# A change to a kernel

A Trainium2 kernel in Tile for eight cores. Each change is traced through the code before it is run; then its result is given, and at the end why.

## The inputs

From the reference program:

~~~python
kernel_name = 'mk_xattn_ffn_d2_seqx_r4_2d5f15'
~~~

The reference program's inputs, by name, type and shape, before any split over the cores:

~~~text
x: bfloat16 [8, 112, 1024]
ctx_4096: bfloat16 [8, 375, 1024]
mask_BxSxS2_ff0: bfloat16 [8, 112, 375]
L0_xattn_Wq: bfloat16 [1024, 1024]
L0_xattn_bq: bfloat16 [1024]
L0_xattn_Wk: bfloat16 [1024, 1024]
L0_xattn_bk: bfloat16 [1024]
L0_ffn_A: bfloat16 [4, 16, 1024]
L0_ffn_B: bfloat16 [4, 1024, 16]
L0_ffn_Wr: bfloat16 [4, 1024]
L1_xattn_wq: bfloat16 [1024, 4096]
L1_xattn_wk: bfloat16 [1024, 1024]
L1_xattn_wv: bfloat16 [1024, 1024]
L1_xattn_wo: bfloat16 [4096, 1024]
L1_ffn_route_w: bfloat16 [8, 1024]
L1_ffn_A: bfloat16 [8, 16, 1024]
L1_ffn_Bw: bfloat16 [8, 1024, 16]
~~~

## The kernel

This version passes the check below.

~~~python
import ml_dtypes
import numpy as np
import concourse.bass as bass
from concourse import mybir
from concourse.libnrt import PhysicalAddress, get_dma_mask_from_physical, logical_to_physical_core_id
F32 = mybir.dt.float32
BF16 = mybir.dt.bfloat16
ACT = mybir.ActivationFunctionType
ALU = mybir.AluOpType
AX = mybir.AxisListType
T = 112
S = 375
PC = 125
NC = 3
D = 1024
KD = 8
HQ = 32
HKV = 8
DK = 128
EPS = 1e-5
NEG = -3.0e38
def input_shard_spec():
    allc = ("core_a", "core_b", "hbm")
    return {
        "x": (allc, None, None),
        "ctx_4096": (allc, None, None),
        "mask_BxSxS2_ff0": (allc, None, None),
        "L0_xattn_Wq": (None, ("core_a", "core_b")),
        "L0_xattn_Wk": (None, "hbm"),
    }
def _rope_tables():
    inv = 1.0 / 10000.0 ** (np.arange(0, DK, 2, dtype=np.float32) / DK)
    ang = np.arange(S, dtype=np.float32)[None, :] * inv[:, None]
    cos = np.concatenate([np.cos(ang), np.cos(ang)], axis=0)
    sin = np.concatenate([-np.sin(ang), np.sin(ang)], axis=0)
    return cos.astype(ml_dtypes.bfloat16), sin.astype(ml_dtypes.bfloat16)
def kernel(tc, ins, outs):
    nc = tc.nc
    out = outs[0]
    cos_np, sin_np = _rope_tables()
    consts_d = nc.inline_tensor(np.concatenate([np.eye(128).astype(ml_dtypes.bfloat16), cos_np, sin_np], axis=1), name="consts_c")
    import contextlib
    with contextlib.ExitStack() as es:
        const = es.enter_context(tc.sbuf_pool(name="const", bufs=1))
        wpool = es.enter_context(tc.sbuf_pool(name="wpool", bufs=1))
        work = es.enter_context(tc.sbuf_pool(name="work", bufs=1))
        rot_ = es.enter_context(tc.sbuf_pool(name="rot", bufs=2))
        small = es.enter_context(tc.sbuf_pool(name="small", bufs=4))
        es.enter_context(tc.manual_schedule(engines={mybir.EngineType.PE, mybir.EngineType.SP}))
        psum = es.enter_context(tc.psum_pool(name="psum", bufs=1))
        def ps(tag, bufs, shape=None, dtype=F32):
            return psum.tile(shape or [128, 512], dtype, name=tag, tag=tag, bufs=bufs)
        nc.scalar.preload_act_table_set("natural_log_exp_and_others")
        consts = const.tile([128, 128 + 2 * S], BF16, name="consts")
        nc.scalar.dma_start(out=consts[:], in_=consts_d[:, :])
        ident, cos, sin = consts[:, 0:128], consts[:, 128:128 + S], consts[:, 128 + S:]
        ctx = const.tile([PC, NC, D], BF16, name="ctx")
        cin = ins["ctx_4096"][0].rearrange("(c p) d -> p c d", p=PC)
        for c in range(NC):
            nc.sync.dma_start(out=ctx[:, c, :], in_=cin[:, c, :])
        xs = const.tile([T, D], BF16, name="xs")
        wk_in = ins["L1_xattn_wk"][:, :].rearrange("(k p) n -> p k n", p=128)
        wv_in = ins["L1_xattn_wv"][:, :].rearrange("(k p) n -> p k n", p=128)
        wq_in = ins["L1_xattn_wq"][:, :].rearrange("(k p) n -> p k n", p=128)
        wo_in = ins["L1_xattn_wo"][:, :].rearrange("(h p) n -> p h n", p=128)
        wk0_in = ins["L0_xattn_Wk"][:, :].rearrange("(k p) n -> p k n", p=128)
        def wtile():
            return wpool.tile([128, KD, 512], BF16, name="w", tag="w", bufs=10)
        wk_t = [wtile(), wtile()]
        nc.sync.dma_start(out=wk_t[0][:, :, 0:256], in_=wk_in[:, :, 0:256])
        nc.sync.dma_start(out=xs[:], in_=ins["x"][0])
        wq0 = wpool.tile([128, KD, 256], BF16, name="wq0")
        nc.sync.dma_start(out=wq0[:], in_=ins["L0_xattn_Wq"][:, :].rearrange("(k p) n -> p k n", p=128))
        wk0 = wtile()
        for h in range(2):
            nc.sync.dma_start(out=wk0[:, :, h * 256:(h + 1) * 256], in_=wk0_in[:, :, h * 256:(h + 1) * 256])
        bqr = const.tile([KD, 128], BF16, name="bqr")
        nc.sync.dma_start(out=bqr[:], in_=ins["L0_xattn_bq"][:].rearrange("(k p) -> k p", p=128))
        nc.sync.dma_start(out=wk_t[0][:, :, 256:512], in_=wk_in[:, :, 256:512])
        nc.sync.dma_start(out=wk_t[1][:], in_=wk_in[:, :, 512:1024])
        ar0 = const.tile([68, D], BF16, name="ar0")
        nc.sync.dma_start(out=ar0[0:64, :], in_=ins["L0_ffn_A"][:, :, :].rearrange("e r f -> (e r) f"))
        nc.sync.dma_start(out=ar0[64:68, :], in_=ins["L0_ffn_Wr"][:, :])
        ones = const.tile([128, 128], BF16, name="ones")
        nc.vector.memset(ones[:], 1.0)
        inv_d = const.tile([128, 128], BF16, name="inv_d")
        nc.vector.memset(inv_d[:], 1.0 / D)
        def rsqrt(a):
            nc.scalar.activation(out=a, in_=a, func=ACT.Ln)
            nc.scalar.activation(out=a, in_=a, func=ACT.Exp, scale=-0.5)
        def ln_stats(src):
            st = small.tile([T, 2, nc.vector.BN_STATS_DIM], F32, name="st", tag="st")
            for h in range(2):
                nc.vector.bn_stats(out=st[:, h, :], in_=src[:, h * 512:(h + 1) * 512])
            mv = small.tile([T, 2], F32, name="mv", tag="mv")
            nc.vector.bn_aggr(out=mv[:], in_=st[:])
            rs = small.tile([T, 1], F32, name="rs", tag="rs")
            nc.vector.tensor_scalar(out=rs[:], in0=mv[:, 1:2], scalar1=EPS, scalar2=None, op0=ALU.add)
            rsqrt(rs[:])
            ln = rot_.tile([T, D], BF16, name="ln", tag="ln")
            for h in range(2):
                nc.vector.tensor_scalar(out=ln[:, h * 512:(h + 1) * 512], in0=src[:, h * 512:(h + 1) * 512],
                                        scalar1=mv[:, 0:1], scalar2=rs[:, 0:1], op0=ALU.subtract, op1=ALU.mult)
            return ln
        def ln_T(ln, tag):
            lt = work.tile([128, KD, T], BF16, name=tag)
            tp = ps("tp", 2, [128, KD, 128], BF16)
            for h in range(2):
                for k in range(h * 4, h * 4 + 4):
                    nc.tensor.transpose(tp[:, k, 0:T], ln[:, k * 128:(k + 1) * 128], ident[0:T, 0:T])
            nc.vector.tensor_copy(out=lt[:, 0:4, :], in_=tp[:, 0:4, 0:T])
            nc.scalar.copy(out=lt[:, 4:8, :], in_=tp[:, 4:8, 0:T])
            return lt
        def rope(dst, src, width, tab, cs, sn, eng):
            rt = rot_.tile([128, 512], BF16, name="rt", tag="rt")
            nc.scalar.copy(out=rt[0:64, 0:width], in_=src[64:128, 0:width])
            nc.scalar.copy(out=rt[64:128, 0:width], in_=src[0:64, 0:width])
            nc.vector.tensor_tensor(out=dst, in0=tab(src[:, 0:width], None), in1=tab(None, cs), op=ALU.mult)
            t2 = rot_.tile([128, 512], BF16, name="t2", tag="t2")
            eng.tensor_tensor(out=tab(t2[:, 0:width], None), in0=tab(rt[:, 0:width], None), in1=tab(None, sn), op=ALU.mult)
            nc.vector.tensor_tensor(out=dst, in0=dst, in1=tab(t2[:, 0:width], None), op=ALU.add)
        def warm(n):
            p = ps("s", 2)
            for _ in range(n):
                nc.tensor.matmul(p[:, 0:128], ones[:], ones[:], start=True, stop=True)
        warm(28)
        ct = const.tile([128, KD, S], BF16, name="ct")
        for c in range(NC):
            tp = ps("tp", 2, [128, KD, 128], BF16)
            for k in range(KD):
                nc.tensor.transpose(tp[:, k, 0:PC], ctx[:, c, k * 128:(k + 1) * 128], ident[0:PC, 0:PC])
            nc.scalar.copy(out=ct[:, 0:4, c * PC:(c + 1) * PC], in_=tp[:, 0:4, 0:PC])
            nc.vector.tensor_copy(out=ct[:, 4:8, c * PC:(c + 1) * PC], in_=tp[:, 4:8, 0:PC])
        ln = ln_stats(xs)
        warm(16)
        kT = [const.tile([128, S], BF16, name=f"kT{g}") for g in range(HKV)]
        def k_proj(g):
            p = ps("proj", 2)
            for k in range(KD):
                nc.tensor.matmul(p[:, 0:S], wk_t[g // 4][:, k, (g % 4) * 128:(g % 4 + 1) * 128], ct[:, k, :], start=k == 0, stop=k == KD - 1)
            rope(kT[g][:], p, S, lambda a, t: a if t is None else t, cos, sin, nc.vector)
        k_proj(0)
        k_proj(1)
        lt0 = ln_T(ln, "lt0")
        NM = 2 * 512 + 4
        msl = work.tile([128, NM], BF16, name="msl")
        tp = ps("tp", 2, [128, KD, 128], BF16)
        nc.tensor.transpose(tp[:, 0, 0:KD], bqr[:], ident[0:KD, 0:KD])
        bq = const.tile([128, KD], BF16, name="bq")
        nc.vector.tensor_copy(out=bq[:], in_=tp[:, 0, 0:KD])
        pm = [ps("proj", 2), ps("proj", 2)]
        def m_block(h, kk):
            for k in range(KD):
                nc.tensor.matmul(pm[kk][:, h * 256:(h + 1) * 256], wq0[:, k, kk * 128:(kk + 1) * 128],
                                 wk0[:, k, h * 256:(h + 1) * 256], start=k == 0, stop=k == KD - 1)
        m_block(0, 0)
        m_block(0, 1)
        m_block(1, 0)
        nc.scalar.copy(out=msl[:, 0:512], in_=pm[0][:])
        pb = ps("s", 2)
        for j in range(4):
            for k in range(KD):
                nc.tensor.matmul(pb[:, j:j + 1], wk0[:, k, j * 128:(j + 1) * 128], bq[:, k:k + 1], start=k == 0, stop=k == KD - 1)
        nc.vector.tensor_copy(out=msl[:, 1024:1028], in_=pb[:, 0:4])
        m_block(1, 1)
        nc.scalar.copy(out=msl[:, 512:768], in_=pm[1][:, 0:256])
        nc.vector.tensor_copy(out=msl[:, 768:1024], in_=pm[1][:, 256:512])
        mall = work.tile([128, 8, NM], BF16, name="mall", tag="big")
        with tc.collective(replica_groups=[list(range(8))], shared_outs=[mall[:]], sems=1) as cc:
            (recv,) = cc.sems
            inc = cc.remote_dma_broadcast_einops(mall[:], msl[:], remote_sem=recv, repeat="R p f -> S p R f")
            cc.wait_inc(recv, inc, acquire=[mall[:]])
        every = [work.tile([T, 7, 512], BF16, name=f"every{h}") for h in range(2)]
        mine = [work.tile([T, 512], BF16, name=f"mine{h}") for h in range(2)]
        wv_t = [wtile(), wtile()]
        nc.vector.tensor_copy(out=wv_t[0][0:1, 0, 0:1], in_=msl[0:1, 1023:1024])
        nc.sync.dma_start(out=wv_t[0][:, :, 0:256], in_=wv_in[:, :, 0:256])
        nc.sync.dma_start(out=wv_t[0][:, :, 256:512], in_=wv_in[:, :, 256:512])
        b0 = const.tile([128, 4, 8, 16], BF16, name="b0")
        nc.sync.dma_start(out=b0[:], in_=ins["L0_ffn_B"][:, :, :].rearrange("e (p j) r -> p e j r", p=128))
        nc.sync.dma_start(out=wv_t[1][:], in_=wv_in[:, :, 512:1024])
        mask = const.tile([T, S], BF16, name="mask")
        nc.sync.dma_start(out=mask[:], in_=ins["mask_BxSxS2_ff0"][0])
        a1 = const.tile([128, D], BF16, name="a1")
        rw1 = const.tile([8, D], BF16, name="rw1")
        b1 = const.tile([128, 8, 8, 16], BF16, name="b1")
        wq_t, wo_t = [], []
        def load_wq(g):
            t = wtile()
            nc.sync.dma_start(out=t[:], in_=wq_in[:, :, g * 512:(g + 1) * 512])
            wq_t.append(t)
        def load_wo(g):
            t = wtile()[:].rearrange("p (h a) n -> p h (a n)", a=2)
            nc.sync.dma_start(out=t, in_=wo_in[:, g * 4:(g + 1) * 4, :])
            wo_t.append(t)
        load_wq(0); load_wq(1)
        nc.sync.dma_start(out=a1[:], in_=ins["L1_ffn_A"][:, :, :].rearrange("e r f -> (e r) f"))
        nc.sync.dma_start(out=rw1[:], in_=ins["L1_ffn_route_w"][:, :])
        load_wq(2)
        nc.sync.dma_start(out=b1[:], in_=ins["L1_ffn_Bw"][:, :, :].rearrange("e (p j) r -> p e j r", p=128))
        for g in range(3, HKV):
            load_wo(g - 3); load_wq(g)
        for g in range(HKV - 3, HKV):
            load_wo(g)
        for g in range(2, HKV):
            k_proj(g)
        at0 = const.tile([128, KD, 69], BF16, name="at0")
        tp = ps("tp", 2, [128, KD, 128], BF16)
        for k in range(KD):
            nc.tensor.transpose(tp[:, k, 0:68], ar0[:, k * 128:(k + 1) * 128], ident[0:68, 0:68])
        nc.scalar.copy(out=at0[:, :, 0:68], in_=tp[:, :, 0:68])
        nc.vector.memset(at0[:, :, 68:69], 1.0 / D)
        b0p = const.tile([128, 8, 64], BF16, name="b0p")
        nc.gpsimd.tensor_copy(out=b0p[:].rearrange("p j (e r) -> p e j r", e=4), in_=b0[:])
        bt0 = const.tile([64, 128, KD], BF16, name="bt0")
        bt0f = bt0[:].rearrange("e p j -> e (p j)")
        b1p = const.tile([128, 8, 128], BF16, name="b1p")
        nc.gpsimd.tensor_copy(out=b1p[:].rearrange("p j (e r) -> p e j r", e=8), in_=b1[:])
        bt1 = const.tile([128, 128, KD], BF16, name="bt1")
        bt1f = bt1[:].rearrange("e p j -> e (p j)")
        def bt0_T():
            tp = ps("tp", 2, [128, KD, 128], BF16)
            for j in range(8):
                nc.tensor.transpose(tp[0:64, j, :], b0p[:, j, :], ident)
            nc.scalar.mul(out=bt0[:].rearrange("e p j -> e j p"), in_=tp[0:64, :, :], mul=4.0)
        vv = const.tile([PC, NC, D], BF16, name="vv")
        fill = []
        def v_half(h, c, part, box):
            def go():
                if part == 0:
                    box.append(ps("proj", 2))
                p = box[0]
                for k in range(part * 4, part * 4 + 4):
                    nc.tensor.matmul(p[0:PC, :], ct[:, k, c * PC:(c + 1) * PC], wv_t[h][:, k, :], start=k == 0, stop=k == KD - 1)
                if part == 1:
                    nc.scalar.copy(out=vv[:, c, h * 512:(h + 1) * 512], in_=p[0:PC, :])
            return go
        for h in range(2):
            for c in range(NC):
                box = []
                fill += [v_half(h, c, 0, box), v_half(h, c, 1, box)]
        def filler(n):
            for _ in range(n):
                if fill:
                    fill.pop(0)()
        qb = work.tile([128, KD], F32, name="qb")
        for h in range(2):
            nc.vector.tensor_copy(out=qb[:, h * 4:(h + 1) * 4], in_=mall[:, h, 1024:1028])
        q0T = work.tile([128, KD, T], BF16, name="q0T")
        for j in range(KD):
            p = ps("s", 2)
            for k in range(KD):
                col = (k % 2) * 512 + (j % 4) * 128
                nc.tensor.matmul(p[:, 0:T], mall[:, (k // 2) * 2 + j // 4, col:col + 128], lt0[:, k, :],
                                 start=k == 0, stop=k == KD - 1)
            if j % 2:
                nc.vector.tensor_scalar(out=q0T[:, j, :], in0=p[:, 0:T], scalar1=qb[:, j:j + 1], scalar2=None, op0=ALU.add)
            else:
                nc.scalar.activation(out=q0T[:, j, :], in_=p[:, 0:T], func=ACT.Identity, bias=qb[:, j:j + 1])
        accs = [ps("acc", 2, [128, 4, T]), ps("acc", 2, [128, 4, T])]
        for k in range(KD):
            nc.tensor.matmul(accs[k // 4][:, k % 4, :], xs[:, k * 128:(k + 1) * 128], ident[0:T, 0:T], start=k % 4 == 0, stop=False)
        p = ps("s", 2)
        for j in range(KD):
            nc.tensor.matmul(p[0:T, 0:S], q0T[:, j, :], ct[:, j, :], start=j == 0, stop=j == KD - 1)
        nm = small.tile([T, 1], F32, name="nm", tag="nm")
        nc.vector.tensor_reduce(out=nm[:], in_=p[0:T, 0:S], axis=AX.X, op=ALU.max, negate=True)
        sc0 = 1.0 / 32.0
        nc.vector.tensor_scalar(out=nm[:], in0=nm[:], scalar1=sc0, scalar2=None, op0=ALU.mult)
        pr = rot_.tile([T, S], BF16, name="pr", tag="pr", bufs=8)
        sm = small.tile([T, 1], F32, name="sm", tag="sm", bufs=8)
        nc.scalar.activation(out=pr[:], in_=p[0:T, 0:S], func=ACT.Exp, bias=nm[:, 0:1], scale=sc0, accum_out=sm[:])
        rc = small.tile([T, 1], F32, name="rc", tag="rc", bufs=8)
        nc.vector.reciprocal(out=rc[:], in_=sm[:])
        nc.vector.tensor_scalar(out=pr[:], in0=pr[:], scalar1=rc[:, 0:1], scalar2=None, op0=ALU.mult)
        filler(2)
        tp = ps("tp", 2, [128, KD, 128], BF16)
        for c in range(NC):
            nc.tensor.transpose(tp[0:PC, c, 0:T], pr[:, c * PC:(c + 1) * PC], ident[0:T, 0:T])
        prT = work.tile([PC, NC, T], BF16, name="prT")
        nc.vector.tensor_copy(out=prT[:], in_=tp[0:PC, 0:NC, 0:T])
        bt0_T()
        for k in range(KD):
            for c in range(NC):
                nc.tensor.matmul(accs[k // 4][:, k % 4, :], ctx[:, c, k * 128:(k + 1) * 128], prT[:, c, :], start=False, stop=c == NC - 1 and k % 4 == 3)
        def evac_sq(tag):
            xT = work.tile([128, KD, T], BF16, name="xT" + tag, tag="xT")
            sq = work.tile([128, KD, T], BF16, name="sq" + tag, tag="sq")
            for b in range(2):
                nc.vector.tensor_copy(out=xT[:, b * 4:(b + 1) * 4, :], in_=accs[b][:])
                nc.scalar.activation(out=sq[:, b * 4:(b + 1) * 4, :], in_=accs[b][:], func=ACT.Square)
            return xT, sq
        csn0 = const.tile([T, 68], F32, name="csn0")
        xT, sq = evac_sq("a")
        filler(1)
        p = ps("s", 2)
        for k in range(KD):
            nc.tensor.matmul(p[0:T, 0:68], ones[:, 0:T], at0[:, k, 0:68], start=k == 0, stop=k == KD - 1)
        nc.scalar.mul(out=csn0[:], in_=p[0:T, 0:68], mul=-1.0)
        p = ps("s", 2)
        p2 = ps("s", 2)
        for b in range(2):
            for k in range(b * 4, b * 4 + 4):
                nc.tensor.matmul(p[0:T, 0:69], xT[:, k, :], at0[:, k, :], start=k == 0, stop=k == KD - 1)
            for k in range(b * 4, b * 4 + 4):
                nc.tensor.matmul(p2[0:T, 0:1], sq[:, k, :], inv_d[:, 0:1], start=k == 0, stop=k == KD - 1)
        mn = work.tile([T, 1], F32, name="mn")
        nc.vector.tensor_copy(out=mn[:], in_=p[0:T, 68:69])
        rs = work.tile([T, 1], F32, name="rs0")
        nc.vector.scalar_tensor_tensor(out=rs[:], in0=mn[:], scalar=mn[:, 0:1], in1=p2[0:T, 0:1], op0=ALU.mult, op1=ALU.subtract)
        nc.vector.tensor_scalar(out=rs[:], in0=rs[:], scalar1=-1.0, scalar2=EPS, op0=ALU.mult, op1=ALU.add)
        rsqrt(rs[:])
        lg = work.tile([T, 8], F32, name="lg")
        nc.vector.memset(lg[:], NEG)
        nc.vector.scalar_tensor_tensor(out=lg[:, 0:4], in0=csn0[:, 64:68], scalar=mn[:, 0:1], in1=p[0:T, 64:68], op0=ALU.mult, op1=ALU.add)
        top = work.tile([T, 8], F32, name="top")
        nc.vector.max(out=top[:], in_=lg[:])
        mu0 = work.tile([T, 64], F32, name="mu0")
        nc.vector.scalar_tensor_tensor(out=mu0[:], in0=csn0[:, 0:64], scalar=mn[:, 0:1], in1=p[0:T, 0:64], op0=ALU.mult, op1=ALU.add)
        ntop = work.tile([T, 1], F32, name="ntop")
        nc.vector.tensor_scalar(out=ntop[:], in0=top[:, 0:1], scalar1=rs[:, 0:1], scalar2=-1.0, op0=ALU.mult, op1=ALU.mult)
        ge = work.tile([T, 4], F32, name="ge")
        nc.scalar.activation(out=ge[:], in_=lg[:, 0:4], func=ACT.Exp, bias=ntop[:, 0:1], scale=rs[:, 0:1])
        gs = work.tile([T, 1], F32, name="gs")
        gate = work.tile([T, 4], F32, name="gate")
        nc.vector.scalar_tensor_tensor(out=gate[:], in0=lg[:, 0:4], scalar=top[:, 1:2], in1=ge[:],
                                       op0=ALU.is_ge, op1=ALU.mult, accum_out=gs[:])
        nc.vector.reciprocal(out=gs[:], in_=gs[:])
        nc.vector.tensor_scalar(out=gate[:], in0=gate[:], scalar1=gs[:, 0:1], scalar2=rs[:, 0:1], op0=ALU.mult, op1=ALU.mult)
        gm = work.tile([T, 4, 16], BF16, name="gm")
        nc.vector.tensor_tensor(out=gm[:], in0=mu0[:].rearrange("t (e r) -> t e r", r=16),
                                in1=gate[:].unsqueeze(2).to_broadcast([T, 4, 16]), op=ALU.mult)
        filler(2)
        tp = ps("tp", 2, [128, KD, 128], BF16)
        nc.tensor.transpose(tp[0:64, 0, 0:T], gm[:].rearrange("t e r -> t (e r)"), ident[0:T, 0:T])
        gmT = work.tile([64, T], BF16, name="gmT")
        nc.vector.tensor_copy(out=gmT[:], in_=tp[0:64, 0, 0:T])
        for k in range(KD):
            nc.tensor.matmul(accs[k // 4][:, k % 4, :], bt0f[:, k * 128:(k + 1) * 128], gmT[:], start=False, stop=k % 4 == 3, skip_group_check=True)
        xT, sq = evac_sq("b")
        filler(1)
        p = ps("s", 2)
        for k in range(KD):
            nc.tensor.matmul(p[:, 0:T], inv_d[:], xT[:, k, :], start=k == 0, stop=k == KD - 1)
        mnb = work.tile([128, T], F32, name="mnb")
        nc.scalar.copy(out=mnb[:], in_=p[:, 0:T])
        p2 = ps("s", 2)
        for k in range(KD):
            nc.tensor.matmul(p2[:, 0:T], inv_d[:], sq[:, k, :], start=k == 0, stop=k == KD - 1)
        lt2 = work.tile([128, KD, T], BF16, name="lt2")
        for b in range(2):
            nc.vector.tensor_tensor(out=lt2[:, b * 4:(b + 1) * 4, :], in0=accs[b][:], in1=mnb[:].unsqueeze(1).to_broadcast([128, 4, T]), op=ALU.subtract)
        m2 = work.tile([128, T], F32, name="m2")
        nc.scalar.activation(out=m2[:], in_=mnb[:], func=ACT.Square)
        rsb = work.tile([128, T], F32, name="rsb")
        nc.vector.scalar_tensor_tensor(out=rsb[:], in0=p2[:, 0:T], scalar=EPS, in1=m2[:], op0=ALU.add, op1=ALU.subtract)
        rsqrt(rsb[:])
        cosq = work.tile([128, T], BF16, name="cosq")
        nc.vector.tensor_tensor(out=cosq[:], in0=cos[:, 0:T], in1=rsb[:], op=ALU.mult)
        sinq = work.tile([128, T], BF16, name="sinq")
        nc.vector.tensor_tensor(out=sinq[:], in0=sin[:, 0:T], in1=rsb[:], op=ALU.mult)
        filler(2)
        msk = const.tile([T, S], F32, name="msk")
        nc.gpsimd.tensor_scalar(out=msk[:], in0=mask[:], scalar1=float(np.sqrt(DK)), scalar2=None, op0=ALU.mult)
        isq = float(1.0 / np.sqrt(DK))
        def tab(a, t):
            if t is None:
                return a.rearrange("p (h t) -> p h t", h=4)
            return t[:, 0:T].unsqueeze(1).to_broadcast([128, 4, T])
        qT, oT = {}, {}
        def q_parts(g):
            box = []
            def part(i):
                def go():
                    if i == 0:
                        box.append(ps("proj", 2))
                    p = box[0]
                    for k in range(KD):
                        nc.tensor.matmul(p[:, i * T:(i + 1) * T], wq_t[g][:, k, i * 128:(i + 1) * 128], lt2[:, k, :],
                                         start=k == 0, stop=k == KD - 1)
                    if i == 3:
                        qT[g] = rot_.tile([128, 4, T], BF16, name="qT", tag="qT", bufs=3)
                        rope(qT[g][:], p, 4 * T, tab, cosq, sinq, nc.gpsimd)
                return go
            return [part(i) for i in range(4)]
        def wo_mm(g, i, k, last=False):
            nc.tensor.matmul(accs[k // 4][:, k % 4, :], wo_t[g][:, i, k * 128:(k + 1) * 128], oT[g][:, i * T:(i + 1) * T],
                             start=False, stop=last, skip_group_check=True)
        def wo_parts(g):
            return [lambda i=i: [wo_mm(g, i, k) for k in range(KD)] for i in range(4)]
        for f in q_parts(0) + q_parts(1):
            f()
        at1 = const.tile([128, KD, 137], BF16, name="at1")
        csn = const.tile([T, 136], F32, name="csn")
        def at1_T():
            tp = ps("tp", 2, [128, KD, 128], BF16)
            for k in range(KD):
                nc.tensor.transpose(tp[:, k, :], a1[:, k * 128:(k + 1) * 128], ident)
            nc.scalar.copy(out=at1[:, :, 0:128], in_=tp[:])
        def rw1_T():
            tp = ps("tp", 2, [128, KD, 128], BF16)
            for k in range(KD):
                nc.tensor.transpose(tp[:, k, 0:8], rw1[:, k * 128:(k + 1) * 128], ident[0:8, 0:8])
            nc.scalar.copy(out=at1[:, :, 128:136], in_=tp[:, :, 0:8])
            nc.vector.memset(at1[:, :, 136:137], 1.0 / D)
        def bt1_T():
            tp = ps("tp", 2, [128, KD, 128], BF16)
            for j in range(8):
                nc.tensor.transpose(tp[:, j, :], b1p[:, j, :], ident)
            nc.scalar.copy(out=bt1[:].rearrange("e p j -> e j p"), in_=tp[:])
        def colsum():
            p = ps("s", 2)
            for k in range(KD):
                nc.tensor.matmul(p[0:T, 0:136], ones[:, 0:T], at1[:, k, 0:136], start=k == 0, stop=k == KD - 1)
            nc.scalar.mul(out=csn[:], in_=p[0:T, 0:136], mul=-1.0)
        prs, pT, box_o = {}, {}, {}
        def s_head(g, i):
            s = ps("s", 2)
            nc.tensor.matmul(s[0:T, 0:S], qT[g][:, i, :], kT[g][:], start=True, stop=True)
            nmx = small.tile([T, 1], F32, name="nmx", tag="nmx", bufs=8)
            nc.vector.tensor_tensor_reduce(out=s[0:T, 0:S], in0=s[0:T, 0:S], in1=msk[:], scale=-isq, scalar=3.0e38,
                                           op0=ALU.add, op1=ALU.min, accum_out=nmx[:])
            pr = rot_.tile([T, S], BF16, name="pr", tag="pr", bufs=8)
            sm = small.tile([T, 1], F32, name="sm", tag="sm", bufs=8)
            nc.scalar.activation(out=pr[:], in_=s[0:T, 0:S], func=ACT.Exp, bias=nmx[:, 0:1], scale=-1.0, accum_out=sm[:])
            rc = small.tile([T, 1], F32, name="rc", tag="rc", bufs=8)
            nc.vector.reciprocal(out=rc[:], in_=sm[:])
            nc.vector.tensor_scalar(out=pr[:], in0=pr[:], scalar1=rc[:, 0:1], scalar2=None, op0=ALU.mult)
            prs[g, i] = pr
        def t_chunk(g, c):
            if c == 0:
                pT[g] = rot_.tile([PC, NC, 4 * T], BF16, name="pT", tag="pT")
            tp = ps("tp", 2, [128, 1024], BF16)
            for i in range(4):
                nc.tensor.transpose(tp[0:PC, i * T:(i + 1) * T], prs[g, i][:, c * PC:(c + 1) * PC], ident[0:T, 0:T])
            if c == 1:
                nc.vector.tensor_copy(out=pT[g][:, c, :], in_=tp[0:PC, 0:4 * T])
            else:
                nc.scalar.copy(out=pT[g][:, c, :], in_=tp[0:PC, 0:4 * T])
        def av(g):
            o = ps("proj", 2)
            for c in range(NC):
                nc.tensor.matmul(o[:, 0:4 * T], vv[:, c, g * 128:(g + 1) * 128], pT[g][:, c, :], start=c == 0, stop=c == NC - 1)
            oT[g] = rot_.tile([128, 4 * T], BF16, name="oT", tag="oT", bufs=3)
            nc.scalar.copy(out=oT[g][:], in_=o[:, 0:4 * T])
        extra = [at1_T, rw1_T, bt1_T, colsum]
        for g in range(HKV):
            qp = q_parts(g + 2) if g + 2 < HKV else []
            wp = wo_parts(g - 2) if g >= 2 else []
            for i in range(4):
                s_head(g, i)
                if g:
                    if i == 1:
                        t_chunk(g - 1, 0); t_chunk(g - 1, 1)
                    elif i == 2:
                        t_chunk(g - 1, 2)
                    elif i == 3:
                        av(g - 1)
                else:
                    filler(1)
                if qp:
                    qp[i]()
                if wp:
                    wp[i]()
                elif g == 1:
                    extra[i]()
        g = HKV - 1
        for f in wo_parts(g - 1):
            f()
        for c in range(NC):
            t_chunk(g, c)
        av(g)
        for b in range(2):
            for i in range(4):
                for k in range(b * 4, b * 4 + 4):
                    wo_mm(g, i, k, last=i == 3 and k % 4 == 3)
        x3T, sq = evac_sq("c")
        p = ps("s", 2)
        p2 = ps("s", 2)
        for b in range(2):
            for k in range(b * 4, b * 4 + 4):
                nc.tensor.matmul(p[0:T, 0:137], x3T[:, k, :], at1[:, k, :], start=k == 0, stop=k == KD - 1)
            for k in range(b * 4, b * 4 + 4):
                nc.tensor.matmul(p2[0:T, 0:1], sq[:, k, :], inv_d[:, 0:1], start=k == 0, stop=k == KD - 1)
        st2 = work.tile([T, 1], F32, name="st2")
        nc.vector.tensor_copy(out=st2[:], in_=p[0:T, 136:137])
        mu = work.tile([T, 136], F32, name="mu")
        nc.vector.scalar_tensor_tensor(out=mu[:], in0=csn[:], scalar=st2[:, 0:1], in1=p[0:T, 0:136], op0=ALU.mult, op1=ALU.add)
        top1 = work.tile([T, 1], F32, name="top1")
        nc.vector.tensor_reduce(out=top1[:], in_=mu[:, 128:136], axis=AX.X, op=ALU.max)
        nv = work.tile([T, 1], F32, name="nv")
        nc.vector.scalar_tensor_tensor(out=nv[:], in0=st2[:], scalar=st2[:, 0:1], in1=p2[0:T, 0:1], op0=ALU.mult, op1=ALU.subtract)
        nc.vector.tensor_scalar(out=nv[:], in0=nv[:], scalar1=-1.0, scalar2=EPS, op0=ALU.mult, op1=ALU.add)
        nc.vector.reciprocal(out=nv[:], in_=nv[:])
        gate1 = work.tile([T, 8], F32, name="gate1")
        nc.vector.scalar_tensor_tensor(out=gate1[:], in0=mu[:, 128:136], scalar=top1[:, 0:1], in1=mu[:, 128:136], op0=ALU.is_ge, op1=ALU.mult)
        gm1 = work.tile([T, 8, 16], BF16, name="gm1")
        nc.vector.scalar_tensor_tensor(out=gm1[:], in0=mu[:, 0:128].rearrange("t (e r) -> t e r", r=16), scalar=nv[:, 0:1],
                                       in1=gate1[:].unsqueeze(2).to_broadcast([T, 8, 16]), op0=ALU.mult, op1=ALU.mult)
        y = [ps("proj", 2), ps("proj", 2)]
        for k in range(KD):
            nc.tensor.matmul(y[k // 4][0:T, (k % 4) * 128:(k % 4 + 1) * 128], x3T[:, k, :], ident, start=k % 4 == 0, stop=False)
        tp = ps("tp", 2, [128, KD, 128], BF16)
        nc.tensor.transpose(tp[:, 0, 0:T], gm1[:].rearrange("t e r -> t (e r)"), ident[0:T, 0:T])
        gmT1 = work.tile([128, T], BF16, name="gmT1")
        nc.vector.tensor_copy(out=gmT1[:], in_=tp[:, 0, 0:T])
        with tc.collective(replica_groups=[list(range(8))], shared_outs=[e[:] for e in every], sems=2) as cc:
            for h in range(2):
                nc.tensor.matmul(y[h][0:T, :], gmT1[:], bt1f[:, h * 512:(h + 1) * 512], start=False, stop=True)
                if h:
                    nc.scalar.copy(out=mine[h][:], in_=y[h][0:T, :])
                else:
                    nc.vector.tensor_copy(out=mine[h][:], in_=y[h][0:T, :])
            for arm in tc.SwitchCoreId([mybir.EngineType.Pool, mybir.EngineType.SP], n=256):
                rank = arm.logical % 8
                root = logical_to_physical_core_id(arm.logical - rank, arm.node_id_4, trn_type="TRN2")
                pa = PhysicalAddress.from_phys(root)
                masks = [get_dma_mask_from_physical(logical_to_physical_core_id(arm.logical - rank + r, arm.node_id_4, trn_type="TRN2"), root)
                         for r in range(8)]
                if rank == 0:
                    cc.wait_entry_barrier(synchronizes=[e[:] for e in every])
                    for h in range(2):
                        cc.wait_inc(cc.sems[h], sum(bin(m).count("1") for m in masks[1:]), acquire=[every[h][:]])
                    for h in range(2):
                        nc.sync.dma_start(out=out[0, :, h * 512:(h + 1) * 512], in_=mine[h][:])
                        nc.sync.dma_start(out=out[1:8, :, h * 512:(h + 1) * 512].rearrange("b t d -> t b d"), in_=every[h][:])
                else:
                    for h in range(2):
                        cc.remote_dma(every[h][:, rank - 1, :], mine[h][:], remote_sem=cc.sems[h],
                                      pid=pa.pnc, routing_id=pa.rid, dma_engine_mask=masks[rank])
~~~

## The check

Each version is built for the chip and then run in the instruction-level simulator with its race detector on. The run must end, and the outputs must be finite and agree with the reference within bounds. A version can fail by a data race, a semaphore race, a deadlock, NaN or inf, wrong values, a read of memory that it has not written, or a refusal by the build. The simulator fills memory that was never written with NaN and refuses most reads of bytes that still belong to an earlier tile. Tile gives a tile its slot at its first write; tiles of one tag take their slots in the order in which the code first writes them, while other ready work may be reordered; a deadlock over slots is found when the kernel is built. The race detector takes semaphore waits and drains, with what follows from them, as order. Queue order serves between TensorE's matmuls and transposes, except in the row-tile case below; on another engine it does not order a compute instruction's write after an earlier compute instruction's read, whatever the distance. It also counts as data races, when nothing orders them, two engines on one PSUM bank and 32-partition quadrant, reads included; two matmuls from different row tiles of one tiling mode into one bank and quadrant; and two Pool instructions in which different Q7 cores both read or both write the same 16 partitions, the cores being counted from each operand's start partition. A wait on an engine's compute instruction covers its earlier compute instructions. Most reads of SBUF or PSUM bytes last written under another tensor's name are refused, padding included.

## Change 1, to the kernel above

~~~diff
--- before.py
+++ after.py
@@ -81,6 +81,14 @@
         ar0 = const.tile([68, D], BF16, name="ar0")
         nc.sync.dma_start(out=ar0[0:64, :], in_=ins["L0_ffn_A"][:, :, :].rearrange("e r f -> (e r) f"))
         nc.sync.dma_start(out=ar0[64:68, :], in_=ins["L0_ffn_Wr"][:, :])
+        b0 = const.tile([128, 4, 8, 16], BF16, name="b0")
+        nc.sync.dma_start(out=b0[:], in_=ins["L0_ffn_B"][:, :, :].rearrange("e (p j) r -> p e j r", p=128))
+        a1 = const.tile([128, D], BF16, name="a1")
+        nc.sync.dma_start(out=a1[:], in_=ins["L1_ffn_A"][:, :, :].rearrange("e r f -> (e r) f"))
+        rw1 = const.tile([8, D], BF16, name="rw1")
+        nc.sync.dma_start(out=rw1[:], in_=ins["L1_ffn_route_w"][:, :])
+        b1 = const.tile([128, 8, 8, 16], BF16, name="b1")
+        nc.sync.dma_start(out=b1[:], in_=ins["L1_ffn_Bw"][:, :, :].rearrange("e (p j) r -> p e j r", p=128))
         ones = const.tile([128, 128], BF16, name="ones")
         nc.vector.memset(ones[:], 1.0)
         inv_d = const.tile([128, 128], BF16, name="inv_d")
@@ -108,8 +116,7 @@
             for h in range(2):
                 for k in range(h * 4, h * 4 + 4):
                     nc.tensor.transpose(tp[:, k, 0:T], ln[:, k * 128:(k + 1) * 128], ident[0:T, 0:T])
-            nc.vector.tensor_copy(out=lt[:, 0:4, :], in_=tp[:, 0:4, 0:T])
-            nc.scalar.copy(out=lt[:, 4:8, :], in_=tp[:, 4:8, 0:T])
+            nc.vector.tensor_copy(out=lt[:], in_=tp[:, :, 0:T])
             return lt
         def rope(dst, src, width, tab, cs, sn, eng):
             rt = rot_.tile([128, 512], BF16, name="rt", tag="rt")
@@ -129,8 +136,10 @@
             tp = ps("tp", 2, [128, KD, 128], BF16)
             for k in range(KD):
                 nc.tensor.transpose(tp[:, k, 0:PC], ctx[:, c, k * 128:(k + 1) * 128], ident[0:PC, 0:PC])
-            nc.scalar.copy(out=ct[:, 0:4, c * PC:(c + 1) * PC], in_=tp[:, 0:4, 0:PC])
-            nc.vector.tensor_copy(out=ct[:, 4:8, c * PC:(c + 1) * PC], in_=tp[:, 4:8, 0:PC])
+            if c == 1:
+                nc.vector.tensor_copy(out=ct[:, :, c * PC:(c + 1) * PC], in_=tp[:, :, 0:PC])
+            else:
+                nc.scalar.copy(out=ct[:, :, c * PC:(c + 1) * PC], in_=tp[:, :, 0:PC])
         ln = ln_stats(xs)
         warm(16)
         kT = [const.tile([128, S], BF16, name=f"kT{g}") for g in range(HKV)]
@@ -141,20 +150,20 @@
             rope(kT[g][:], p, S, lambda a, t: a if t is None else t, cos, sin, nc.vector)
         k_proj(0)
         k_proj(1)
-        lt0 = ln_T(ln, "lt0")
         NM = 2 * 512 + 4
         msl = work.tile([128, NM], BF16, name="msl")
+        pm = [ps("proj", 2), ps("proj", 2)]
+        def m_block(h, kk):
+            for k in range(KD):
+                nc.tensor.matmul(pm[kk][:, h * 256:(h + 1) * 256], wq0[:, k, kk * 128:(kk + 1) * 128],
+                                 wk0[:, k, h * 256:(h + 1) * 256], start=k == 0, stop=k == KD - 1)
+        m_block(0, 0)
+        m_block(0, 1)
+        lt0 = ln_T(ln, "lt0")
         tp = ps("tp", 2, [128, KD, 128], BF16)
         nc.tensor.transpose(tp[:, 0, 0:KD], bqr[:], ident[0:KD, 0:KD])
         bq = const.tile([128, KD], BF16, name="bq")
         nc.vector.tensor_copy(out=bq[:], in_=tp[:, 0, 0:KD])
-        pm = [ps("proj", 2), ps("proj", 2)]
-        def m_block(h, kk):
-            for k in range(KD):
-                nc.tensor.matmul(pm[kk][:, h * 256:(h + 1) * 256], wq0[:, k, kk * 128:(kk + 1) * 128],
-                                 wk0[:, k, h * 256:(h + 1) * 256], start=k == 0, stop=k == KD - 1)
-        m_block(0, 0)
-        m_block(0, 1)
         m_block(1, 0)
         nc.scalar.copy(out=msl[:, 0:512], in_=pm[0][:])
         pb = ps("s", 2)
@@ -163,27 +172,21 @@
                 nc.tensor.matmul(pb[:, j:j + 1], wk0[:, k, j * 128:(j + 1) * 128], bq[:, k:k + 1], start=k == 0, stop=k == KD - 1)
         nc.vector.tensor_copy(out=msl[:, 1024:1028], in_=pb[:, 0:4])
         m_block(1, 1)
-        nc.scalar.copy(out=msl[:, 512:768], in_=pm[1][:, 0:256])
-        nc.vector.tensor_copy(out=msl[:, 768:1024], in_=pm[1][:, 256:512])
+        nc.scalar.copy(out=msl[:, 512:1024], in_=pm[1][:])
         mall = work.tile([128, 8, NM], BF16, name="mall", tag="big")
         with tc.collective(replica_groups=[list(range(8))], shared_outs=[mall[:]], sems=1) as cc:
             (recv,) = cc.sems
             inc = cc.remote_dma_broadcast_einops(mall[:], msl[:], remote_sem=recv, repeat="R p f -> S p R f")
             cc.wait_inc(recv, inc, acquire=[mall[:]])
-        every = [work.tile([T, 7, 512], BF16, name=f"every{h}") for h in range(2)]
-        mine = [work.tile([T, 512], BF16, name=f"mine{h}") for h in range(2)]
+        every = [work.tile([T, 7, 256], BF16, name=f"every{h}") for h in range(4)]
+        mine = [work.tile([T, 256], BF16, name=f"mine{h}") for h in range(4)]
         wv_t = [wtile(), wtile()]
         nc.vector.tensor_copy(out=wv_t[0][0:1, 0, 0:1], in_=msl[0:1, 1023:1024])
         nc.sync.dma_start(out=wv_t[0][:, :, 0:256], in_=wv_in[:, :, 0:256])
         nc.sync.dma_start(out=wv_t[0][:, :, 256:512], in_=wv_in[:, :, 256:512])
-        b0 = const.tile([128, 4, 8, 16], BF16, name="b0")
-        nc.sync.dma_start(out=b0[:], in_=ins["L0_ffn_B"][:, :, :].rearrange("e (p j) r -> p e j r", p=128))
         nc.sync.dma_start(out=wv_t[1][:], in_=wv_in[:, :, 512:1024])
         mask = const.tile([T, S], BF16, name="mask")
         nc.sync.dma_start(out=mask[:], in_=ins["mask_BxSxS2_ff0"][0])
-        a1 = const.tile([128, D], BF16, name="a1")
-        rw1 = const.tile([8, D], BF16, name="rw1")
-        b1 = const.tile([128, 8, 8, 16], BF16, name="b1")
         wq_t, wo_t = [], []
         def load_wq(g):
             t = wtile()
@@ -193,16 +196,12 @@
             t = wtile()[:].rearrange("p (h a) n -> p h (a n)", a=2)
             nc.sync.dma_start(out=t, in_=wo_in[:, g * 4:(g + 1) * 4, :])
             wo_t.append(t)
-        load_wq(0); load_wq(1)
-        nc.sync.dma_start(out=a1[:], in_=ins["L1_ffn_A"][:, :, :].rearrange("e r f -> (e r) f"))
-        nc.sync.dma_start(out=rw1[:], in_=ins["L1_ffn_route_w"][:, :])
-        load_wq(2)
-        nc.sync.dma_start(out=b1[:], in_=ins["L1_ffn_Bw"][:, :, :].rearrange("e (p j) r -> p e j r", p=128))
+        load_wq(0); load_wq(1); load_wq(2)
         for g in range(3, HKV):
             load_wo(g - 3); load_wq(g)
         for g in range(HKV - 3, HKV):
             load_wo(g)
-        for g in range(2, HKV):
+        for g in range(2, 6):
             k_proj(g)
         at0 = const.tile([128, KD, 69], BF16, name="at0")
         tp = ps("tp", 2, [128, KD, 128], BF16)
@@ -223,6 +222,39 @@
             for j in range(8):
                 nc.tensor.transpose(tp[0:64, j, :], b0p[:, j, :], ident)
             nc.scalar.mul(out=bt0[:].rearrange("e p j -> e j p"), in_=tp[0:64, :, :], mul=4.0)
+        at1 = const.tile([128, KD, 137], BF16, name="at1")
+        csn = const.tile([T, 136], F32, name="csn")
+        def at1_T():
+            tp = ps("tp", 2, [128, KD, 128], BF16)
+            for k in range(KD):
+                nc.tensor.transpose(tp[:, k, :], a1[:, k * 128:(k + 1) * 128], ident)
+            nc.scalar.copy(out=at1[:, :, 0:128], in_=tp[:])
+        def rw1_T():
+            tp = ps("tp", 2, [128, KD, 128], BF16)
+            for k in range(KD):
+                nc.tensor.transpose(tp[:, k, 0:8], rw1[:, k * 128:(k + 1) * 128], ident[0:8, 0:8])
+            nc.scalar.copy(out=at1[:, :, 128:136], in_=tp[:, :, 0:8])
+            nc.vector.memset(at1[:, :, 136:137], 1.0 / D)
+        def bt1_T():
+            tp = ps("tp", 2, [128, KD, 128], BF16)
+            for j in range(8):
+                nc.tensor.transpose(tp[:, j, :], b1p[:, j, :], ident)
+            nc.scalar.copy(out=bt1[:].rearrange("e p j -> e j p"), in_=tp[:])
+        def colsum():
+            p = ps("s", 2)
+            for k in range(KD):
+                nc.tensor.matmul(p[0:T, 0:136], ones[:, 0:T], at1[:, k, 0:136], start=k == 0, stop=k == KD - 1)
+            nc.scalar.mul(out=csn[:], in_=p[0:T, 0:136], mul=-1.0)
+        at1_T()
+        rw1_T()
+        bt0_T()
+        bt1_T()
+        colsum()
+        csn0 = const.tile([T, 68], F32, name="csn0")
+        p = ps("s", 2)
+        for k in range(KD):
+            nc.tensor.matmul(p[0:T, 0:68], ones[:, 0:T], at0[:, k, 0:68], start=k == 0, stop=k == KD - 1)
+        nc.scalar.mul(out=csn0[:], in_=p[0:T, 0:68], mul=-1.0)
         vv = const.tile([PC, NC, D], BF16, name="vv")
         fill = []
         def v_half(h, c, part, box):
@@ -245,18 +277,15 @@
                     fill.pop(0)()
         qb = work.tile([128, KD], F32, name="qb")
         for h in range(2):
-            nc.vector.tensor_copy(out=qb[:, h * 4:(h + 1) * 4], in_=mall[:, h, 1024:1028])
+            nc.gpsimd.tensor_copy(out=qb[:, h * 4:(h + 1) * 4], in_=mall[:, h, 1024:1028])
         q0T = work.tile([128, KD, T], BF16, name="q0T")
-        for j in range(KD):
-            p = ps("s", 2)
-            for k in range(KD):
-                col = (k % 2) * 512 + (j % 4) * 128
-                nc.tensor.matmul(p[:, 0:T], mall[:, (k // 2) * 2 + j // 4, col:col + 128], lt0[:, k, :],
-                                 start=k == 0, stop=k == KD - 1)
-            if j % 2:
-                nc.vector.tensor_scalar(out=q0T[:, j, :], in0=p[:, 0:T], scalar1=qb[:, j:j + 1], scalar2=None, op0=ALU.add)
-            else:
-                nc.scalar.activation(out=q0T[:, j, :], in_=p[:, 0:T], func=ACT.Identity, bias=qb[:, j:j + 1])
+        for h in range(2):
+            p = ps("s", 2, [128, 4, T])
+            for j in range(4):
+                for k in range(KD):
+                    col = (k % 2) * 512 + j * 128
+                    nc.tensor.matmul(p[:, j, :], mall[:, (k // 2) * 2 + h, col:col + 128], lt0[:, k, :], start=k == 0, stop=k == KD - 1)
+            nc.vector.tensor_tensor(out=q0T[:, h * 4:(h + 1) * 4, :], in0=p[:], in1=qb[:, h * 4:(h + 1) * 4].unsqueeze(2).to_broadcast([128, 4, T]), op=ALU.add)
         accs = [ps("acc", 2, [128, 4, T]), ps("acc", 2, [128, 4, T])]
         for k in range(KD):
             nc.tensor.matmul(accs[k // 4][:, k % 4, :], xs[:, k * 128:(k + 1) * 128], ident[0:T, 0:T], start=k % 4 == 0, stop=False)
@@ -279,7 +308,7 @@
             nc.tensor.transpose(tp[0:PC, c, 0:T], pr[:, c * PC:(c + 1) * PC], ident[0:T, 0:T])
         prT = work.tile([PC, NC, T], BF16, name="prT")
         nc.vector.tensor_copy(out=prT[:], in_=tp[0:PC, 0:NC, 0:T])
-        bt0_T()
+        filler(1)
         for k in range(KD):
             for c in range(NC):
                 nc.tensor.matmul(accs[k // 4][:, k % 4, :], ctx[:, c, k * 128:(k + 1) * 128], prT[:, c, :], start=False, stop=c == NC - 1 and k % 4 == 3)
@@ -290,13 +319,8 @@
                 nc.vector.tensor_copy(out=xT[:, b * 4:(b + 1) * 4, :], in_=accs[b][:])
                 nc.scalar.activation(out=sq[:, b * 4:(b + 1) * 4, :], in_=accs[b][:], func=ACT.Square)
             return xT, sq
-        csn0 = const.tile([T, 68], F32, name="csn0")
         xT, sq = evac_sq("a")
         filler(1)
-        p = ps("s", 2)
-        for k in range(KD):
-            nc.tensor.matmul(p[0:T, 0:68], ones[:, 0:T], at0[:, k, 0:68], start=k == 0, stop=k == KD - 1)
-        nc.scalar.mul(out=csn0[:], in_=p[0:T, 0:68], mul=-1.0)
         p = ps("s", 2)
         p2 = ps("s", 2)
         for b in range(2):
@@ -330,7 +354,7 @@
         gm = work.tile([T, 4, 16], BF16, name="gm")
         nc.vector.tensor_tensor(out=gm[:], in0=mu0[:].rearrange("t (e r) -> t e r", r=16),
                                 in1=gate[:].unsqueeze(2).to_broadcast([T, 4, 16]), op=ALU.mult)
-        filler(2)
+        filler(3)
         tp = ps("tp", 2, [128, KD, 128], BF16)
         nc.tensor.transpose(tp[0:64, 0, 0:T], gm[:].rearrange("t e r -> t (e r)"), ident[0:T, 0:T])
         gmT = work.tile([64, T], BF16, name="gmT")
@@ -380,7 +404,7 @@
                                          start=k == 0, stop=k == KD - 1)
                     if i == 3:
                         qT[g] = rot_.tile([128, 4, T], BF16, name="qT", tag="qT", bufs=3)
-                        rope(qT[g][:], p, 4 * T, tab, cosq, sinq, nc.gpsimd)
+                        rope(qT[g][:], p, 4 * T, tab, cosq, sinq, nc.gpsimd if g else nc.vector)
                 return go
             return [part(i) for i in range(4)]
         def wo_mm(g, i, k, last=False):
@@ -390,29 +414,6 @@
             return [lambda i=i: [wo_mm(g, i, k) for k in range(KD)] for i in range(4)]
         for f in q_parts(0) + q_parts(1):
             f()
-        at1 = const.tile([128, KD, 137], BF16, name="at1")
-        csn = const.tile([T, 136], F32, name="csn")
-        def at1_T():
-            tp = ps("tp", 2, [128, KD, 128], BF16)
-            for k in range(KD):
-                nc.tensor.transpose(tp[:, k, :], a1[:, k * 128:(k + 1) * 128], ident)
-            nc.scalar.copy(out=at1[:, :, 0:128], in_=tp[:])
-        def rw1_T():
-            tp = ps("tp", 2, [128, KD, 128], BF16)
-            for k in range(KD):
-                nc.tensor.transpose(tp[:, k, 0:8], rw1[:, k * 128:(k + 1) * 128], ident[0:8, 0:8])
-            nc.scalar.copy(out=at1[:, :, 128:136], in_=tp[:, :, 0:8])
-            nc.vector.memset(at1[:, :, 136:137], 1.0 / D)
-        def bt1_T():
-            tp = ps("tp", 2, [128, KD, 128], BF16)
-            for j in range(8):
-                nc.tensor.transpose(tp[:, j, :], b1p[:, j, :], ident)
-            nc.scalar.copy(out=bt1[:].rearrange("e p j -> e j p"), in_=tp[:])
-        def colsum():
-            p = ps("s", 2)
-            for k in range(KD):
-                nc.tensor.matmul(p[0:T, 0:136], ones[:, 0:T], at1[:, k, 0:136], start=k == 0, stop=k == KD - 1)
-            nc.scalar.mul(out=csn[:], in_=p[0:T, 0:136], mul=-1.0)
         prs, pT, box_o = {}, {}, {}
         def s_head(g, i):
             s = ps("s", 2)
@@ -443,10 +444,13 @@
                 nc.tensor.matmul(o[:, 0:4 * T], vv[:, c, g * 128:(g + 1) * 128], pT[g][:, c, :], start=c == 0, stop=c == NC - 1)
             oT[g] = rot_.tile([128, 4 * T], BF16, name="oT", tag="oT", bufs=3)
             nc.scalar.copy(out=oT[g][:], in_=o[:, 0:4 * T])
-        extra = [at1_T, rw1_T, bt1_T, colsum]
+        wo_queue = [f for g in range(HKV - 1) for f in wo_parts(g)]
+        def wo(n):
+            for _ in range(n):
+                wo_queue.pop(0)()
+        plan = {2: (0, 1, 1, 1), 3: (0, 1, 1, 1), 4: (0, 1, 1, 1), 5: (0, 1, 1, 1), 6: (1, 2, 2, 1), 7: (1, 2, 1, 1)}
         for g in range(HKV):
             qp = q_parts(g + 2) if g + 2 < HKV else []
-            wp = wo_parts(g - 2) if g >= 2 else []
             for i in range(4):
                 s_head(g, i)
                 if g:
@@ -456,20 +460,22 @@
                         t_chunk(g - 1, 2)
                     elif i == 3:
                         av(g - 1)
-                else:
-                    filler(1)
                 if qp:
                     qp[i]()
-                if wp:
-                    wp[i]()
-                elif g == 1:
-                    extra[i]()
+                if g == 0 and i < 2:
+                    k_proj(6 + i)
+                elif g < 2:
+                    filler(1)
+                else:
+                    wo(plan[g][i])
         g = HKV - 1
-        for f in wo_parts(g - 1):
-            f()
-        for c in range(NC):
-            t_chunk(g, c)
+        wo(3)
+        t_chunk(g, 0); t_chunk(g, 1)
+        wo(1)
+        t_chunk(g, 2)
+        wo(1)
         av(g)
+        wo(len(wo_queue))
         for b in range(2):
             for i in range(4):
                 for k in range(b * 4, b * 4 + 4):
@@ -482,15 +488,15 @@
                 nc.tensor.matmul(p[0:T, 0:137], x3T[:, k, :], at1[:, k, :], start=k == 0, stop=k == KD - 1)
             for k in range(b * 4, b * 4 + 4):
                 nc.tensor.matmul(p2[0:T, 0:1], sq[:, k, :], inv_d[:, 0:1], start=k == 0, stop=k == KD - 1)
-        st2 = work.tile([T, 1], F32, name="st2")
-        nc.vector.tensor_copy(out=st2[:], in_=p[0:T, 136:137])
+        st2 = p[0:T, 136:137]
         mu = work.tile([T, 136], F32, name="mu")
-        nc.vector.scalar_tensor_tensor(out=mu[:], in0=csn[:], scalar=st2[:, 0:1], in1=p[0:T, 0:136], op0=ALU.mult, op1=ALU.add)
+        nc.vector.scalar_tensor_tensor(out=mu[:], in0=csn[:], scalar=st2, in1=p[0:T, 0:136], op0=ALU.mult, op1=ALU.add)
         top1 = work.tile([T, 1], F32, name="top1")
         nc.vector.tensor_reduce(out=top1[:], in_=mu[:, 128:136], axis=AX.X, op=ALU.max)
         nv = work.tile([T, 1], F32, name="nv")
-        nc.vector.scalar_tensor_tensor(out=nv[:], in0=st2[:], scalar=st2[:, 0:1], in1=p2[0:T, 0:1], op0=ALU.mult, op1=ALU.subtract)
-        nc.vector.tensor_scalar(out=nv[:], in0=nv[:], scalar1=-1.0, scalar2=EPS, op0=ALU.mult, op1=ALU.add)
+        m2c = work.tile([T, 1], F32, name="m2c")
+        nc.scalar.activation(out=m2c[:], in_=st2, func=ACT.Square)
+        nc.vector.scalar_tensor_tensor(out=nv[:], in0=p2[0:T, 0:1], scalar=EPS, in1=m2c[:], op0=ALU.add, op1=ALU.subtract)
         nc.vector.reciprocal(out=nv[:], in_=nv[:])
         gate1 = work.tile([T, 8], F32, name="gate1")
         nc.vector.scalar_tensor_tensor(out=gate1[:], in0=mu[:, 128:136], scalar=top1[:, 0:1], in1=mu[:, 128:136], op0=ALU.is_ge, op1=ALU.mult)
@@ -504,13 +510,14 @@
         nc.tensor.transpose(tp[:, 0, 0:T], gm1[:].rearrange("t e r -> t (e r)"), ident[0:T, 0:T])
         gmT1 = work.tile([128, T], BF16, name="gmT1")
         nc.vector.tensor_copy(out=gmT1[:], in_=tp[:, 0, 0:T])
-        with tc.collective(replica_groups=[list(range(8))], shared_outs=[e[:] for e in every], sems=2) as cc:
+        with tc.collective(replica_groups=[list(range(8))], shared_outs=[e[:] for e in every], sems=4) as cc:
             for h in range(2):
                 nc.tensor.matmul(y[h][0:T, :], gmT1[:], bt1f[:, h * 512:(h + 1) * 512], start=False, stop=True)
-                if h:
-                    nc.scalar.copy(out=mine[h][:], in_=y[h][0:T, :])
-                else:
-                    nc.vector.tensor_copy(out=mine[h][:], in_=y[h][0:T, :])
+                for q in range(2):
+                    if h:
+                        nc.vector.tensor_copy(out=mine[2 * h + q][:], in_=y[h][0:T, q * 256:(q + 1) * 256])
+                    else:
+                        nc.scalar.copy(out=mine[2 * h + q][:], in_=y[h][0:T, q * 256:(q + 1) * 256])
             for arm in tc.SwitchCoreId([mybir.EngineType.Pool, mybir.EngineType.SP], n=256):
                 rank = arm.logical % 8
                 root = logical_to_physical_core_id(arm.logical - rank, arm.node_id_4, trn_type="TRN2")
@@ -519,12 +526,12 @@
                          for r in range(8)]
                 if rank == 0:
                     cc.wait_entry_barrier(synchronizes=[e[:] for e in every])
-                    for h in range(2):
+                    for h in range(4):
                         cc.wait_inc(cc.sems[h], sum(bin(m).count("1") for m in masks[1:]), acquire=[every[h][:]])
-                    for h in range(2):
-                        nc.sync.dma_start(out=out[0, :, h * 512:(h + 1) * 512], in_=mine[h][:])
-                        nc.sync.dma_start(out=out[1:8, :, h * 512:(h + 1) * 512].rearrange("b t d -> t b d"), in_=every[h][:])
+                    for h in range(4):
+                        nc.sync.dma_start(out=out[0, :, h * 256:(h + 1) * 256], in_=mine[h][:])
+                        nc.sync.dma_start(out=out[1:8, :, h * 256:(h + 1) * 256].rearrange("b t d -> t b d"), in_=every[h][:])
                 else:
-                    for h in range(2):
+                    for h in range(4):
                         cc.remote_dma(every[h][:, rank - 1, :], mine[h][:], remote_sem=cc.sems[h],
                                       pid=pa.pnc, routing_id=pa.rid, dma_engine_mask=masks[rank])
~~~

### Trace

1. Hunks in order.
 - Loads of `b0`, `a1`, `rw1`, `b1` move ahead on the SP queue.
 - `ln_T` and the `ct` evacuation use one engine per `tp` bank.
 - `pm` and two `m_block` calls precede `ln_T`.
 - The upper `msl` copy becomes one ScalarE copy.
 - `every`/`mine` become four tiles of 256 columns.
 - `k_proj(6)` and `k_proj(7)` move into the head loop (tag "proj").
 - The at1/rw1/bt0/bt1/colsum/csn0 work moves before `q0T` (tags "tp", "s").
 - `qb` is written by GpSimd; `q0T` uses two [128, 4, T] banks.
 - Filler counts change; `rope` for g=0 runs on VectorE.
 - A `wo_queue` with `plan` replaces `wp`.
 - `st2` becomes a PSUM slice; `m2c` is new.
 - The last collective has four semaphores.

2. Early loads and space. `b0`, `a1`, `rw1`, `b1` keep names and shapes, each written by its DMA before `b0p`, `b1p`, `at1_T`, `rw1_T` read it. `every` was 2·7·512·2 = 14336 bytes per partition and is 4·7·256·2 = 14336; `mine` stays 2048. `m2c` replaces `st2`. Space does not grow.

3. Evacuations. `tp` is 8·128·2 = 2048 bytes, one bank; `ct[:, :, ...]` covers all eight k for c = 0, 1, 2. `lt[:]` is [128, 8, T], matching `tp[:, :, 0:T]`. `msl[:, 512:1024]` takes the full 512 columns of `pm[1]`, after `m_block(0,1)` filled 0:256 and `m_block(1,1)` filled 256:512. The second block's first_mm clears bits, not data, and the first block is complete.

4. Moved preparation. Does every operand exist by then? `at0` has columns 0:68 and 68 written just above; `b0p`, `bt0`, `b1p`, `bt1` are declared above; `at1` columns 0:136 come from `at1_T` and `rw1_T` before `colsum`, and 136 from the memset. PE stands behind Pool for `b1p`, and Pool may stand behind the first collective. Of PE's work, that collective needs only what fills each core's `msl`, whose matmuls are earlier in PE order, so no cross-core cycle closes.

5. `qb`, `q0T`. GpSimd reads `mall` and writes `qb`, both SBUF. Both copies start at partition 0, so each core keeps its own 16 partitions. The bank tile is 4·112 = 448 fp32, under 512. Groups j = 0..3 in it are opened one after another, so a later first_mm touches no open sum. The index `(k//2)*2 + h` with `col = (k%2)*512 + j*128` equals the former one with j//4 = h and j%4 = j. VectorE adds one PSUM and one SBUF tensor: legal.

6. Fillers. Twelve parts. Calls: 2 (0,1), 1 (2), 1 (3), 3 (4,5,6), 1 (7), 2 (8,9). Loop g=0: i=2 runs 10, i=3 runs 11. `vv` columns 0:512 are complete after part 5 and the rest after part 11, before `av(0)` at g=1, i=3.

7. "proj" has two slots and PE order is manual. At g=0, i=0, `qp[0]` takes slot A and holds it until `qp[3]` at i=3. `k_proj(6)` takes B. At i=1 `k_proj(7)` needs a slot while A is still open: does PE block for ever? Slots come from a free pool. B frees when `rope` finishes reading, two ScalarE copies and one VectorE multiply, none depending on later PE work. So `k_proj(7)` gets B, then filler part 10 takes B at i=2, finished at i=3. A strictly rotating allocator would hand A to `k_proj(7)` and lock up, but allocation from the free pool is not rotation. From g=1 to g=5, `qp[0]` holds one slot and `av` the other.

8. `kT[6]` and `kT[7]` are written at g=0 and first read at g=6 and 7. At that point `wk_t[1]` is still held, since its tile frees only after its readers.

9. "w" has ten slots. Held after `load_wq(3)`: wk_t0, wk_t1, wk0, wv0, wv1, wq0, wq1, wq2, wo0, wq3 = 10. Frees then follow: wk0, wk_t0 (k_proj 3), wv0 (part 5), wq0, wq1, wk_t1 (g=0 i=1), wv1 and wq2 (g=0 i=3), wq3 (g=1), wq4 (g=2), wq5 (g=3). The eleven later loads are wo1, wq4, wo2, wq5, wo3, wq6, wo4, wq7, wo5, wo6, wo7. wq5 is needed at g=3, wq7 at g=5, wo7 at the end. Each has a slot before PE needs it; no cycle.

10. `wo_queue` holds 7·4 = 28. Pops: g=2..5 three each = 12 (indices 0–11), g=6 six (12–17), g=7 five (18–22), then 3, 1, 1 = 28; the final `wo(len(wo_queue))` pops none. Availability: index 0 at g=2 needs oT[0] from g=1; index 4 at g=3 needs oT[1] from g=2; index 8 at g=4 needs oT[2] from g=3; index 16 at g=6 needs oT[4] from g=5; index 20 at g=7 needs oT[5] from g=6; index 24 after the loop needs oT[6] from g=7. All present.

11. `oT` has three slots. oT[3] at g=4 i=3 needs oT[0], last read by index 3 at g=3. oT[4] at g=5 needs oT[1], index 7 at g=4 i=2. oT[5] at g=6 i=3 needs oT[2], index 11 at g=5 i=3. oT[6] at g=7 needs oT[3], index 15 at g=6 i=2. oT[7] needs oT[4], index 19 at g=7 i=1. Each release precedes its demand in PE order. `qT`, `pr` and `pT` keep their rhythm.

12. Closing statistics. In `mu`, `scalar=st2` and `in1=p[...]` both lie in PSUM. The Trainium skill's PSUM page allows a VectorE instruction one PSUM tensor input and says pointer scalars do not count; `csn` is in SBUF. `st2` is fp32 at partition 0. Could ScalarE's `m2c` read collide with VectorE on that bank? Both name the same tile `p`, and Tile serializes two engines on one bank within a tensor, reads included; `evac_sq` has the same shape of access on `accs[b]`. `nv` = p2 + EPS − mean², algebraically the former value.

13. Last collective. `mine[2h+q]` takes columns q·256 of `y[h]`, so tile index h covers output columns h·256:(h+1)·256. Each of seven senders raises each `cc.sems[h]` by one remote DMA with its own mask; the wait is the same sum of mask bits per semaphore. One semaphore serves one tile, so increments for different tiles cannot be mistaken for each other. `acquire` precedes the output DMAs. The body of the collective helper is not printed.

14. Weighing. No access lacks an owner or order, and the arithmetic matches. The riskiest new access is `k_proj(7)`'s third "proj" tile while `q_parts(2)` is half done; the free slot left by `k_proj(6)` after its `rope` reads closes it. A pass is forecast, with the remaining risk in slot choice there.

Verdict before the run: it passes the check (chance of passing: 84 in 100).

### Result

The version passed the check.

## Why change 1 passed

A near version deadlocked:

~~~text
concourse.bass_interp.DeadlockException: Deadlock detected!
Tile proj_972 (needed by I-973, InstMatmult from kernel.py::149) is waiting for a slot of tag 'proj' (without tag= or offset=, a tile's tag is its name) of pool 'psum' (bufs=2); all of that tag's slots are held by proj_940, proj_949.
Tile w_407 (needed by I-408, InstDMACopy from kernel.py::193) is waiting for a slot of tag 'w' (without tag= or offset=, a tile's tag is its name) of pool 'wpool' (bufs=10); all of that tag's slots are held by w_123, w_380, w_391, w_393, w_395, w_397, w_399, w_401, w_403, w_405.
If the tiles on a line above must be live at the same time, raise bufs= for their tag or give some of them another tag.
~~~

From that version to this one:

~~~diff
--- before.py
+++ after.py
@@ -463,6 +463,6 @@
                 if qp:
                     qp[i]()
-                if g == 0 and i in (1, 2):
-                    k_proj(5 + i)
+                if g == 0 and i < 2:
+                    k_proj(6 + i)
                 elif g < 2:
                     filler(1)
@@ -495,6 +495,7 @@
         nc.vector.tensor_reduce(out=top1[:], in_=mu[:, 128:136], axis=AX.X, op=ALU.max)
         nv = work.tile([T, 1], F32, name="nv")
-        nc.vector.scalar_tensor_tensor(out=nv[:], in0=st2, scalar=st2, in1=p2[0:T, 0:1], op0=ALU.mult, op1=ALU.subtract)
-        nc.vector.tensor_scalar(out=nv[:], in0=nv[:], scalar1=-1.0, scalar2=EPS, op0=ALU.mult, op1=ALU.add)
+        m2c = work.tile([T, 1], F32, name="m2c")
+        nc.scalar.activation(out=m2c[:], in_=st2, func=ACT.Square)
+        nc.vector.scalar_tensor_tensor(out=nv[:], in0=p2[0:T, 0:1], scalar=EPS, in1=m2c[:], op0=ALU.add, op1=ALU.subtract)
         nc.vector.reciprocal(out=nv[:], in_=nv[:])
         gate1 = work.tile([T, 8], F32, name="gate1")
~~~

The tightest place is tag `proj`, with two slots, during g = 0. `qp[0]` takes one slot and holds it until `qp[3]` at i = 3. The other must therefore be free whenever a new `proj` tile is first written.

The line `if g == 0 and i < 2:` keeps that so. `k_proj(6)` and `k_proj(7)` each run whole, and each frees its slot once `rope` has read it. Ten filler parts have run before the loop, so part 10, the opening half of the last V block, comes at i = 2, and part 11 closes it at i = 3.

The near version had `i in (1, 2)`. Its i = 0 turn ran `filler(1)`, opening that V block beside the unfinished q tile. `k_proj(6)` at i = 1 was a third tile, while part 11 and `qp[3]` both stood later in the manual PE order. `proj_972` is that tile: the message puts its matmul at `kernel.py::149`, which by the hunk headers is the matmul in `k_proj`. `proj_940` and `proj_949` are then the q and V tiles. The `w_407` line is likely a consequence: stopped PE work never releases weight tiles such as `wk_t[1]`.

The deciding rule, from the message and the code, is that a tile keeps its slot until its last use, and bufs=2 leaves no third. The second hunk has no part in the deadlock: it takes away an `nv` instruction with two tensor inputs in PSUM, `st2` and `p2[0:T, 0:1]`, a fault that the near version, stopped over slots, never came to show.

The trace in hindsight. The forecast was right. Step 7 decided it, together with step 6's count of twelve filler parts, ten before the loop. The counts recompute: 14336 and 2048 bytes, 28 `wo_queue` entries, eleven later weight loads. Step 7 left one doubt, "A strictly rotating allocator would hand A to `k_proj(7)` and lock up"; the clean build settles that this order gets its slots. Step 7 did not test the neighbouring order that fails, with an opened V half held across a `k_proj`. Step 13 rested on a collective helper whose body is not printed. The near version's deadlock was found at build, so no program reached a chip.

To carry over. When work is moved between fillers under a manual PE order, count the tiles of each tag opened but not finished at every trip, split halves included, and compare that with bufs before placing another tile of the tag there.
